# A change to a kernel

A Trainium2 kernel in Tile for eight cores. Each change is traced through the code before it is run; then its result is given, and at the end why.

## The inputs

From the reference program:

~~~python
kernel_name = 'mk_recurrent_d1_jaxref_r4_57ef6a'
~~~

The reference program's inputs, by name, type and shape, before any split over the cores:

~~~text
L0_attn_x: bfloat16 [4, 1024, 256]
L0_attn_Wq: bfloat16 [256, 1024]
L0_attn_bq: bfloat16 [1024]
L0_attn_Wkv: bfloat16 [256, 256]
L0_attn_bkv: bfloat16 [256]
L0_attn_Wo: bfloat16 [1024, 256]
L0_ffn_router_w: bfloat16 [256, 8]
L0_ffn_router_b: bfloat16 [8]
L0_ffn_w1: bfloat16 [8, 256, 1024]
L0_ffn_b1: bfloat16 [8, 1024]
L0_ffn_w2: bfloat16 [8, 1024, 256]
L0_ffn_b2: bfloat16 [8, 256]
~~~

## The kernel

This version passes the check below.

~~~python
import math
import ml_dtypes
import numpy as np
import concourse.bass as bass
import concourse.tile as tile
from concourse import libnrt, mybir
dt = mybir.dt
AF = mybir.ActivationFunctionType
ALU = mybir.AluOpType
AX = mybir.AxisListType
BF, F16, F32, I32, U32 = dt.bfloat16, dt.float16, dt.float32, dt.int32, dt.uint32
T, D, H, HD, E, FF = 1024, 256, 8, 128, 8, 1024
NB = T // 128
CAP = 512
SCALE = 1.0 / math.sqrt(HD)
NEG = -1.0e30
def input_shard_spec():
    return {"L0_attn_x": (("core_a", "core_b"), None, None)}
def _tables():
    pos = np.arange(T, dtype=np.float32)[:, None]
    inv = np.exp(-math.log(10000.0) * np.arange(0, HD, 2, dtype=np.float32) / HD).astype(np.float32)
    ang = pos * inv[None, :]
    pe = np.zeros((T, HD), np.float32)
    pe[:, 0::2] = np.sin(ang)
    pe[:, 1::2] = np.cos(ang)
    blk = pe.reshape(NB, 64, 2, HD).transpose(0, 2, 1, 3)
    pe_k = np.ascontiguousarray(blk.reshape(T, HD).T).astype(np.float16)
    pe_q = np.stack([np.ascontiguousarray(blk[:, h].reshape(512, HD).T) for h in range(2)]).astype(np.float16)
    r = np.arange(64)
    ktok = (2 * r[None, :] + np.arange(2)[:, None]).reshape(128)
    mask = np.zeros((2, 128, 192), np.float32)
    for h in range(2):
        m = np.where(ktok[None, :] > (2 * r + h)[:, None], NEG, 0.0)
        mask[h, :, 0:128] = np.concatenate([m, m])
        mask[h, :, 128:192] = m.T
    return pe_k, pe_q, mask.astype(ml_dtypes.bfloat16)
def kernel(tc, ins, outs):
    nc = tc.nc
    out = outs[0]
    x = ins["L0_attn_x"]
    pid = nc.partition_id()
    half = pid % 2
    pe_k_np, pe_q_np, mask_np = _tables()
    pe_k_d = nc.inline_tensor(pe_k_np, name="pe_k_table")
    pe_q_d = nc.inline_tensor(pe_q_np, name="pe_q_table")
    mask_d = nc.inline_tensor(mask_np, name="mask_table")
    with (
        tc.sbuf_pool(name="const", bufs=1) as cp,
        tc.sbuf_pool(name="work", bufs=2) as wp,
        tc.tile_pool(name="dr", bufs=1, space=bass.MemoryType.DRAM) as dp,
        tc.psum_pool(name="ps_v", bufs=3) as ps_v,
        tc.psum_pool(name="ps_t", bufs=1) as ps_t,
    ):
        V = nc.vector
        ps_s_cm = tc.psum_pool(name="ps_s", bufs=2)
        ps_s = ps_s_cm.__enter__()
        xk = cp.tile([128, NB, D], BF, name="xk", tag="ba")
        xv = x[0].rearrange("(g j r s) d -> g s r j d", g=2, r=64, s=2)
        for g in (1, 0):
            for s in range(2):
                eng = nc.sync if s == 0 else nc.scalar
                eng.dma_start(out=xk[64 * s:64 * s + 64, 4 * g:4 * g + 4, :], in_=xv[g, s])
        vec = cp.tile([128, 128], BF, name="vec")
        V.memset(vec[:], 0.0)
        wact = cp.tile([128, 1], F32, name="wact")
        V.memset(wact[:], 0.0)
        nc.scalar.activation(wact[:], wact[:], AF.Exp)
        wkv = cp.tile([128, 2, 256], BF, name="wkv")
        nc.sync.dma_start(out=wkv[:], in_=ins["L0_attn_Wkv"][:, :].rearrange("(k p) n -> p k n", p=128))
        wq = cp.tile([128, 2, 1024], BF, name="wq", tag="bb")
        nc.sync.dma_start(out=wq[:], in_=ins["L0_attn_Wq"][:, :].rearrange("(k p) n -> p k n", p=128))
        nc.scalar.dma_start(out=vec[0:8, :], in_=ins["L0_attn_bq"][:].rearrange("(a b) -> a b", b=128))
        nc.scalar.dma_start(out=vec[8:10, :], in_=ins["L0_attn_bkv"][:].rearrange("(a b) -> a b", b=128))
        nc.scalar.dma_start(out=vec[10:74, :], in_=ins["L0_ffn_b1"][:, :].rearrange("e (a b) -> (e a) b", b=128))
        nc.scalar.dma_start(out=vec[74:90, :], in_=ins["L0_ffn_b2"][:, :].rearrange("e (a b) -> (e a) b", b=128))
        peq = cp.tile([128, 512], F16, name="peq")
        nc.sync.dma_start(out=peq[:], in_=pe_q_d[bass.ds(half, 1)].rearrange("s p n -> (s p) n"))
        pek = cp.tile([128, T], F16, name="pek")
        nc.sync.dma_start(out=pek[:], in_=pe_k_d[:, :])
        xo = cp.tile([128, 4, D], BF, name="xo")
        nc.sync.dma_start(out=xo[:], in_=x[0].rearrange("(t p s) d -> s p t d", p=128, s=2)[bass.ds(half, 1)].rearrange("s p t d -> (s p) t d"))
        maskb = cp.tile([128, 192], BF, name="maskb")
        nc.sync.dma_start(out=maskb[:], in_=mask_d[bass.ds(half, 1)].rearrange("s p n -> (s p) n"))
        rw = cp.tile([128, 2, E], BF, name="rw")
        nc.sync.dma_start(out=rw[:], in_=ins["L0_ffn_router_w"][:, :].rearrange("(k p) e -> p k e", p=128))
        bvb = cp.tile([128, HD], BF, name="bvb")
        nc.sync.dma_start(out=bvb[:], in_=ins["L0_attn_bkv"][HD:2 * HD].partition_broadcast(128))
        rb = cp.tile([128, E], BF, name="rb")
        nc.sync.dma_start(out=rb[:], in_=ins["L0_ffn_router_b"][:].partition_broadcast(128))
        wo = cp.tile([128, H, D], BF, name="wo")
        w1 = cp.tile([128, E, 2, FF], BF, name="w1")
        w2 = cp.tile([128, E, 8, D], BF, name="w2")
        nc.sync.dma_start(out=wo[:], in_=ins["L0_attn_Wo"][:, :].rearrange("(h p) n -> p h n", p=128))
        for e in range(E):
            nc.sync.dma_start(out=w1[:, e], in_=ins["L0_ffn_w1"][e].rearrange("(k p) n -> p k n", p=128))
            nc.sync.dma_start(out=w2[:, e], in_=ins["L0_ffn_w2"][e].rearrange("(c p) n -> p c n", p=128))
        warm = cp.tile([128, 512], BF, name="warm")
        V.memset(warm[:], 0.0)
        wps0 = ps_t.tile([128, 512], F32, name="wps0", tag="pt")
        for i in range(26):
            nc.tensor.matmul(wps0[:], lhsT=warm[:, 0:128], rhs=warm[:], start=True, stop=True)
        mhalf = cp.tile([128, 12], F32, name="mhalf")
        nc.gpsimd.memset(mhalf[:], -0.5)
        id16 = cp.tile([128, 128], F16, name="id16")
        nc.gpsimd.memset(id16[:], 1.0)
        nc.gpsimd.affine_select(out=id16[:], in_=id16[:], pattern=[[-1, 128]], compare_op=ALU.is_equal, fill=0.0, base=0, channel_multiplier=1)
        idb = cp.tile([128, 128], BF, name="idb")
        V.tensor_copy(out=idb[:], in_=id16[:])
        mv = cp.tile([128, 12, 2], F32, name="mv")
        rstd = cp.tile([128, 12], F32, name="rstd")
        xn = cp.tile([128, NB, D], F16, name="xn", tag="bc")
        xno = cp.tile([128, 4, D], BF, name="xno")
        def ln_stats(src, base):
            for j in range(4):
                st = wp.tile([128, 6], F32, name="st", bufs=4)
                V.bn_stats(out=st[:], in_=src[:, j, :])
                V.bn_aggr(out=mv[:, base + j, :], in_=st[:])
            ve = wp.tile([128, 4], F32, name="ve")
            V.tensor_scalar(out=ve[:], in0=mv[:, base:base + 4, 1], scalar1=1e-5, scalar2=None, op0=ALU.add)
            nc.gpsimd.tensor_tensor(out=rstd[:, base:base + 4], in0=ve[:], in1=mhalf[:, base:base + 4], op=ALU.pow)
        def ln_apply(src, dst, base):
            for j in range(4):
                V.tensor_scalar(out=dst[:, j, :], in0=src[:, j, :], scalar1=mv[:, base + j, 0:1], scalar2=rstd[:, base + j:base + j + 1], op0=ALU.subtract, op1=ALU.mult)
        for g in (1, 0):
            ln_stats(xk[:, 4 * g:4 * g + 4, :], 4 * g)
        xnT = cp.tile([128, 2, T], F16, name="xnT", tag="bd")
        kT = cp.tile([128, T], F16, name="kT")
        v = cp.tile([128, NB, HD + 1], BF, name="v")
        nc.gpsimd.memset(v[:, :, HD:HD + 1], 1.0)
        vps = ps_v.tile([128, 128], BF, name="vps", tag="pv")
        nc.tensor.transpose(vps[:], vec[:], idb[:])
        vt = cp.tile([128, 128], F32, name="vt")
        ones = cp.tile([128, 128], BF, name="ones")
        nc.gpsimd.memset(ones[:], 1.0)
        maskT = cp.tile([128, H, 64], BF, name="maskT")
        nc.gpsimd.tensor_copy(out=maskT[:], in_=maskb[:, 128:192].unsqueeze(1).to_broadcast([128, H, 64]))
        q16 = cp.tile([128, NB, H, 64], F16, name="q16")
        h64 = half * 64
        def kproj(g):
            kp = ps_v.tile([128, 512], F32, name="kp", tag="pv")
            for k in range(2):
                nc.tensor.matmul(kp[:], lhsT=wkv[:, k, 0:128], rhs=xnT[:, k, 512 * g:512 * g + 512], start=(k == 0), stop=(k == 1))
            V.scalar_tensor_tensor(out=kT[:, 512 * g:512 * g + 512], in0=kp[:], scalar=vt[:, 8:9], in1=pek[:, 512 * g:512 * g + 512], op0=ALU.add, op1=ALU.add)
        def qproj(g, mode):
            for h2 in range(4):
                if mode == "pe":
                    qp = ps_s.tile([128, 2, 512], F32, name="qp", tag="sp")
                else:
                    qp = ps_v.tile([128, 2, 256], F32, name="qp", tag="pv")
                for a in range(2):
                    hd = 2 * h2 + a
                    act = mode == "pe" and a == 1
                    qv = qp[:, a, 0:256].rearrange("p (m c) -> p m c", c=64)
                    for k in range(2):
                        nc.tensor.matmul(qv, lhsT=wq[:, k, 128 * hd:128 * hd + 128], rhs=xnT[:, k, 512 * g:512 * g + 512].rearrange("p (m c) -> p m c", c=128)[:, :, bass.ds(h64, 64)], start=(k == 0), stop=(k == 1 and not act))
                    if act:
                        nc.tensor.matmul(qp[:, a, 0:256], lhsT=id16[:], rhs=peq[:, 256 * g:256 * g + 256], start=False, stop=True)
                        nc.scalar.activation(q16[:, 4 * g:4 * g + 4, hd, :], qv, AF.Identity, bias=vt[:, hd:hd + 1])
                    else:
                        V.scalar_tensor_tensor(out=q16[:, 4 * g:4 * g + 4, hd, :], in0=qv, scalar=vt[:, hd:hd + 1], in1=peq[:, 256 * g:256 * g + 256].rearrange("p (m c) -> p m c", c=64), op0=ALU.add, op1=ALU.add)
        def vproj(g):
            vp = ps_v.tile([128, 4, 128], F32, name="vp", tag="pv")
            for j in range(4):
                for k in range(2):
                    nc.tensor.matmul(vp[:, j, :], lhsT=xnT[:, k, 512 * g + 128 * j:512 * g + 128 * j + 128], rhs=wkv[:, k, 128:256], start=(k == 0), stop=(k == 1))
            V.tensor_tensor(out=v[:, 4 * g:4 * g + 4, 0:HD], in0=vp[:], in1=bvb[:].unsqueeze(1).to_broadcast([128, 4, HD]), op=ALU.add)
        for g in (1, 0):
            ln_apply(xk[:, 4 * g:4 * g + 4, :], xn[:, 4 * g:4 * g + 4, :], 4 * g)
            tp = ps_v.tile([128, 2, 512], F16, name="tp", tag="pv")
            for j in range(4):
                for k in range(2):
                    nc.tensor.transpose(tp[:, k, 128 * j:128 * j + 128], xn[:, 4 * g + j, 128 * k:128 * k + 128], id16[:])
            if g == 1:
                V.tensor_copy(out=vt[:], in_=vps[:])
            for k in range(2):
                eng = V.tensor_copy if k == 0 else nc.scalar.copy
                eng(xnT[:, k, 512 * g:512 * g + 512], tp[:, k, :])
            if g == 1:
                qproj(1, "pe")
        kproj(0)
        kproj(1)
        aT = cp.tile([128, 4, H, 128], BF, name="aT")
        s_sb = cp.tile([128, 4, D], BF, name="s_sb")
        rcall = cp.tile([128, 7, 4], F32, name="rcall")
        negc = cp.tile([128, 1], F32, name="negc")
        steps = []
        for m in range(NB - 1, 0, -1):
            js = list(range(m + 1))
            for i in range(0, m + 1, 2):
                steps.append((m, js[i:i + 2]))
        sidx = {m: [i for i, st_ in enumerate(steps) if st_[0] == m] for m in range(1, NB)}
        pts, pvs = {}, {}
        def scores(i):
            m, js = steps[i]
            sp = ps_s.tile([128, 2, 512], F32, name="sp")
            qv = q16[:, m, :, :].rearrange("p a c -> p (a c)")
            for a, j in enumerate(js):
                nc.tensor.matmul(sp[:, a, :], lhsT=kT[:, 128 * j:128 * j + 128], rhs=qv, start=True, stop=(j != m))
                if j == m:
                    nc.tensor.matmul(sp[:, a, :], lhsT=idb[:], rhs=maskT[:].rearrange("p a c -> p (a c)"), start=False, stop=True)
            if i == 0:
                cm = cp.tile([128, 1], BF, name="cm")
                V.tensor_reduce(out=cm[:], in_=sp[:, 0, :], op=ALU.max, axis=AX.X)
                cps = ps_t.tile([128, 1], F32, name="cps", tag="pt")
                nc.tensor.matmul(cps[:], lhsT=ones[:], rhs=cm[:], start=True, stop=True)
                V.tensor_scalar(out=negc[:], in0=cps[:], scalar1=-1.06 * SCALE / 128.0, scalar2=None, op0=ALU.mult)
            if js[0] == 0:
                pts[m] = wp.tile([128, NB, 512], BF, name="pt", tag="hh")
            n = len(js)
            nc.scalar.activation(pts[m][:, js[0]:js[0] + n, :], sp[:, 0:n, :], AF.Exp, bias=negc[:, 0:1], scale=SCALE)
        def values(m, u):
            p = u // 2
            if u % 2 == 0:
                pvs[m, p] = ps_v.tile([128, 2, HD + 1], F32, name=f"pv{p}", tag="pv")
            pv = pvs[m, p]
            for j in range(m + 1):
                nc.tensor.matmul(pv[:, u % 2, :], lhsT=pts[m][:, j, 128 * u:128 * u + 128], rhs=v[:, j, :], start=(j == 0), stop=(j == m))
            if u % 2 == 1:
                rc = rcall[:, m - 1, 2 * p:2 * p + 2]
                V.reciprocal(out=rc, in_=pv[:, :, HD])
                an = wp.tile([128, 2, HD], BF, name=f"an{p}", bufs=2)
                V.tensor_tensor(out=an[:], in0=pv[:, :, 0:HD], in1=rc.unsqueeze(2).to_broadcast([128, 2, HD]), op=ALU.mult)
                ans.setdefault(m, []).append(an)
        ans = {}
        def flush(m):
            tp = ps_t.tile([128, 4, 128], BF, name="atp", tag="pt")
            for u in range(4):
                nc.tensor.transpose(tp[:, u, :], ans[m][u // 2][:, u % 2, :], idb[:])
            t, q = m // 2, m % 2
            V.tensor_copy(out=aT[:, t, :, 64 * q:64 * q + 64], in_=tp[:].rearrange("p u (h c) -> p (u h) c", h=2))
        def exact_unit(m, hp, pT):
            n = 128 * (m + 1)
            sp = ps_s.tile([128, T], F32, name="spx", tag="sp")
            lhsT = q16[:, m, 2 * hp:2 * hp + 2, :].rearrange("p a c -> p (a c)")
            for c0 in range(0, n, 512):
                w = min(512, n - c0)
                nc.tensor.matmul(sp[:, c0:c0 + w], lhsT=lhsT, rhs=kT[:, c0:c0 + w], start=True, stop=(c0 + w != n))
            nc.tensor.matmul(sp[:, n - 128:n], lhsT=idb[:], rhs=maskb[:, 0:128], start=False, stop=True)
            nm = wp.tile([128, 1], F32, name="nm", bufs=4)
            V.tensor_reduce(out=nm[:], in_=sp[:, 0:n], op=ALU.max, axis=AX.X, negate=True)
            V.tensor_scalar(out=nm[:], in0=nm[:], scalar1=SCALE, scalar2=None, op0=ALU.mult)
            w = 1024 if m else 128
            pr = wp.tile([128, w], F16, name=f"pr{w}", tag="a1" if m else "pr", bufs=1 if m else 4)
            sm = wp.tile([128, 1], F32, name="sm", bufs=4)
            nc.scalar.activation(pr[:, 0:n], sp[:, 0:n], AF.Exp, bias=nm[:, 0:1], scale=SCALE, accum_out=sm[:])
            rc = wp.tile([128, 1], F32, name="rc", bufs=4)
            V.reciprocal(out=rc[:], in_=sm[:])
            V.tensor_scalar(out=pr[:, 0:n], in0=pr[:, 0:n], scalar1=rc[:, 0:1], scalar2=None, op0=ALU.mult)
            return pr
        def exact_t(m, hp, pr, pT):
            tp = ps_t.tile([128, NB, 128], F16, name="ptp", tag="pt")
            for j in range(m + 1):
                nc.tensor.transpose(tp[:, j, :], pr[:, 128 * j:128 * j + 128], id16[:])
            V.tensor_copy(out=pT[:, 0:m + 1, 128 * hp:128 * hp + 128], in_=tp[:, 0:m + 1, :])
        def exact_v(m, pT):
            ap_ = ps_v.tile([128, H, 64], F32, name="ap_", tag="pv")
            for j in range(m + 1):
                nc.tensor.matmul(ap_[:].rearrange("p h c -> p (h c)"), lhsT=v[:, j, 0:HD], rhs=pT[:, j, :], start=(j == 0), stop=(j == m))
            t, q = m // 2, m % 2
            V.tensor_copy(out=aT[:, t, :, 64 * q:64 * q + 64], in_=ap_[:])
        FB = {}
        def first_block(stage):
            if stage == 0:
                sp = ps_v.tile([128, 4, 128], F32, name="sp0", tag="pv")
                for u in range(4):
                    nc.tensor.matmul(sp[:, u, :], lhsT=q16[:, 0, 2 * u:2 * u + 2, :].rearrange("p a c -> p (a c)"), rhs=kT[:, 0:128], start=True, stop=False)
                    nc.tensor.matmul(sp[:, u, :], lhsT=idb[:], rhs=maskb[:, 0:128], start=False, stop=True)
                nm = cp.tile([128, 4], F32, name="nm0")
                V.tensor_reduce(out=nm[:], in_=sp[:], op=ALU.max, axis=AX.X, negate=True)
                V.tensor_scalar(out=nm[:], in0=nm[:], scalar1=SCALE, scalar2=None, op0=ALU.mult)
                pr = FB["pr"] = cp.tile([128, 4, 128], F16, name="pr0")
                sm = FB["sm"] = cp.tile([128, 4], F32, name="sm0")
                for u in range(4):
                    nc.scalar.activation(pr[:, u, :], sp[:, u, :], AF.Exp, bias=nm[:, u:u + 1], scale=SCALE, accum_out=sm[:, u:u + 1])
            elif stage == 1:
                pr, sm = FB["pr"], FB["sm"]
                rc = cp.tile([128, 4], F32, name="rc0")
                V.reciprocal(out=rc[:], in_=sm[:])
                V.tensor_tensor(out=pr[:], in0=pr[:], in1=rc[:].unsqueeze(2).to_broadcast([128, 4, 128]), op=ALU.mult)
            elif stage == 2:
                tp = ps_v.tile([128, 4, 128], F16, name="ptp0", tag="pv")
                for u in range(4):
                    nc.tensor.transpose(tp[:, u, :], FB["pr"][:, u, :], id16[:])
                V.tensor_copy(out=pT0[:, 0, :], in_=tp[:].rearrange("p u c -> p (u c)"))
            else:
                exact_v(0, pT0)
        def attn_exact(m):
            pT = cp.tile([128, NB, 512], F16, name="pT", tag="cs")
            for hp in range(4):
                exact_t(m, hp, exact_unit(m, hp, pT), pT)
            exact_v(m, pT)
        S4 = [128, 4, E]
        R = {}
        def router_a():
            R["tri"] = tri = cp.tile([128, 128], BF, name="tri")
            nc.gpsimd.affine_select(out=tri[:], in_=ones[:], pattern=[[1, 128]], compare_op=ALU.is_gt, fill=0.0, base=0, channel_multiplier=-1)
            R["io8"] = io8 = cp.tile([128, E], F32, name="io8")
            nc.gpsimd.iota(io8[:], pattern=[[1, E]], base=0, channel_multiplier=0, allow_small_or_imprecise_dtypes=True)
            R["iot"] = iot = cp.tile([128, T], F16, name="iot")
            nc.gpsimd.iota(iot[:], pattern=[[1, T]], base=0, channel_multiplier=0, allow_small_or_imprecise_dtypes=True)
            ln_stats(xo[:], 8)
            op_ = ps_v.tile([128, 2, 512], BF, name="op_", tag="pv")
            for t in range(4):
                for k in range(2):
                    nc.tensor.transpose(op_[:, k, 128 * t:128 * t + 128], xo[:, t, 128 * k:128 * k + 128], idb[:])
            xoT = cp.tile([128, 2, 512], BF, name="xoT", tag="fin")
            V.tensor_copy(out=xoT[:], in_=op_[:])
            rp = ps_v.tile([128, 5, E], F32, name="rp", tag="pv")
            for k in range(2):
                nc.tensor.matmul(rp[:, 4, :], lhsT=ones[:], rhs=rw[:, k, :], start=(k == 0), stop=(k == 1))
            for t in range(4):
                for k in range(2):
                    nc.tensor.matmul(rp[:, t, :], lhsT=xoT[:, k, 128 * t:128 * t + 128], rhs=rw[:, k, :], start=(k == 0), stop=(k == 1))
            rs_ = cp.tile([128, 5, E], F32, name="rs_")
            V.tensor_copy(out=rs_[:], in_=rp[:])
            lg = cp.tile(S4, F32, name="lg")
            tmp = cp.tile(S4, F32, name="tmp")
            V.tensor_tensor(out=tmp[:], in0=rs_[:, 4:5, :].to_broadcast(S4), in1=mv[:, 8:12, 0:1].to_broadcast(S4), op=ALU.mult)
            V.tensor_tensor(out=lg[:], in0=rs_[:, 0:4, :], in1=tmp[:], op=ALU.subtract)
            V.tensor_tensor(out=lg[:], in0=lg[:], in1=rstd[:, 8:12].unsqueeze(2).to_broadcast(S4), op=ALU.mult)
            V.tensor_tensor(out=lg[:], in0=lg[:], in1=rb[:].unsqueeze(1).to_broadcast(S4), op=ALU.add)
            R["mx"] = mx = cp.tile([128, 4, 8], F32, name="mx")
            ix = cp.tile([128, 4, 8], U32, name="ix")
            for t in range(4):
                V.max(out=mx[:, t, :], in_=lg[:, t, :])
                V.max_index(out=ix[:, t, :], in_max=mx[:, t, :], in_values=lg[:, t, :])
            ixf = cp.tile([128, 4, 2], F32, name="ixf")
            V.tensor_copy(out=ixf[:], in_=ix[:, :, 0:2])
            R["oh"] = oh = [cp.tile(S4, F32, name=f"oh{i}") for i in range(2)]
            for i in range(2):
                V.tensor_tensor(out=oh[i][:], in0=io8[:].unsqueeze(1).to_broadcast(S4), in1=ixf[:, :, i:i + 1].to_broadcast(S4), op=ALU.is_equal)
            R["keep"] = keep = cp.tile(S4, BF, name="keep")
            V.tensor_tensor(out=keep[:], in0=oh[0][:], in1=oh[1][:], op=ALU.add)
            ln_apply(xo[:], xno[:], 8)
        def router_b():
            keep, oh, tri = R["keep"], R["oh"], R["tri"]
            cpz = ps_v.tile([128, 5, E], F32, name="cpz", tag="pv")
            for t in range(4):
                for u in range(t):
                    nc.tensor.matmul(cpz[:, t, :], lhsT=ones[:], rhs=keep[:, u, :], start=(u == 0), stop=False)
                nc.tensor.matmul(cpz[:, t, :], lhsT=tri[:], rhs=keep[:, t, :], start=(t == 0), stop=True)
            for t in range(4):
                nc.tensor.matmul(cpz[:, 4, :], lhsT=ones[:], rhs=keep[:, t, :], start=(t == 0), stop=(t == 3))
            sc = [cp.tile([128, 16], F32, name=f"sc{i}") for i in range(4)]
            for i in range(4):
                nc.gpsimd.memset(sc[i][:], 0.0)
            V.tensor_copy(out=sc[0][:, 8:16], in_=cpz[:, 4, :])
            for i in range(3):
                V.tensor_tensor(out=sc[i + 1][:, 8:16], in0=sc[i][:, 8:16], in1=sc[i][:, 8 - (1 << i):16 - (1 << i)], op=ALU.add)
            R["ni"] = ni = cp.tile([128, 16], I32, name="ni")
            base = sc[3][:, 7:15]
            pos = cp.tile(S4, F32, name="pos")
            V.tensor_tensor(out=pos[:], in0=cpz[:, 0:4, :], in1=base.unsqueeze(1).to_broadcast(S4), op=ALU.add)
            R["pf"], R["si"] = [], []
            for i in range(2):
                V.tensor_tensor(out=oh[i][:], in0=oh[i][:], in1=pos[:], op=ALU.mult)
                pf = cp.tile([128, 4], F32, name=f"pf{i}")
                V.tensor_reduce(out=pf[:], in_=oh[i][:], op=ALU.add, axis=AX.X)
                si = cp.tile([128, 4], U32, name=f"si{i}")
                V.tensor_copy(out=si[:], in_=pf[:])
                R["pf"].append(pf)
                R["si"].append(si)
            sent = []
            for t in range(4):
                for i in range(2):
                    d = nc.gpsimd.indirect_dma_start(out=xdr[:, :], out_offset=bass.IndirectOffsetOnAxis(ap=R["si"][i][:, t:t + 1], axis=0), in_=xno[:, t, :], in_offset=None)
                    for p in sent:
                        tc.declare_no_dep(d.ins, p.ins, reason="the slots of all scatters are distinct rows")
                    sent.append(d)
            for i in range(2):
                nc.gpsimd.memset(yTe[i][:], 0.0)
            nc.gpsimd.memset(xsT[:, :, T:], 0.0)
            V.tensor_scalar(out=ni[:, 0:8], in0=sc[0][:, 8:16], scalar1=1.0, scalar2=None, op0=ALU.max)
            V.tensor_copy(out=ni[:, 8:16], in_=base)
            R["xg"] = xg = cp.tile([128, 8, D], BF, name="xg", tag="ba")
            rd = nc.sync.dma_start(out=xg[:], in_=xdr[:, :].rearrange("(c p) d -> p c d", p=128))
            for p in sent:
                tc.add_manual_dep(rd.ins, p.ins.name, mybir.DependencyInfo(mybir.DependencyClass.Sync, mybir.DependencyReason.DATA), reason="reads the rows of every scatter")
            mx = R["mx"]
            gd = cp.tile([128, 4], F32, name="gd")
            V.tensor_tensor(out=gd[:], in0=mx[:, :, 1], in1=mx[:, :, 0], op=ALU.subtract)
            ge = cp.tile([128, 4], F32, name="ge")
            nc.scalar.activation(ge[:], gd[:], AF.Exp)
            R["g"] = g = [cp.tile([128, 4], F32, name=f"g{i}") for i in range(2)]
            V.tensor_scalar(out=g[0][:], in0=ge[:], scalar1=1.0, scalar2=None, op0=ALU.add)
            V.reciprocal(out=g[0][:], in_=g[0][:])
            V.tensor_tensor(out=g[1][:], in0=g[0][:], in1=ge[:], op=ALU.mult)
        ct = cp.tile([128, 4, T], F16, name="ct", tag="ct")
        CS = {}
        def gate_rows(t):
            a1 = wp.tile([128, T], F16, name="a1", bufs=1)
            V.tensor_scalar(out=ct[:, t, :], in0=R["iot"][:], scalar1=R["pf"][0][:, t:t + 1], scalar2=R["g"][0][:, t:t + 1], op0=ALU.is_equal, op1=ALU.mult)
            V.tensor_scalar(out=a1[:], in0=R["iot"][:], scalar1=R["pf"][1][:, t:t + 1], scalar2=R["g"][1][:, t:t + 1], op0=ALU.is_equal, op1=ALU.mult)
            V.tensor_tensor(out=ct[:, t, :], in0=ct[:, t, :], in1=a1[:], op=ALU.add)
        def gate_cols(i):
            if i == 0:
                CS["cs"] = cp.tile([128, 8, 4, 128], F16, name="cs", tag="cs")
            cs = CS["cs"]
            tp = ps_v.tile([128, 2, 4, 128], F16, name="ctp", tag="pv")
            for a in range(2):
                for t in range(4):
                    nc.tensor.transpose(tp[:, a, t, :], ct[:, t, 256 * i + 128 * a:256 * i + 128 * a + 128], id16[:])
            V.tensor_copy(out=cs[:, 2 * i:2 * i + 2], in_=tp[:])
        xsT = cp.tile([128, 2, T + CAP], BF, name="xsT")
        yT = cp.tile([128, 2, T + CAP], BF, name="yT")
        def dispatch(i):
            tp = ps_v.tile([128, 2, 512], BF, name="xtp", tag="pv")
            for k in range(2):
                for c in range(4):
                    nc.tensor.transpose(tp[:, k, 128 * c:128 * c + 128], R["xg"][:, 4 * i + c, 128 * k:128 * k + 128], idb[:])
            for k in range(2):
                eng = V.tensor_copy if k == 0 else nc.scalar.copy
                eng(xsT[:, k, 512 * i:512 * i + 512], tp[:, k, :])
        engs = {"pe": nc.tensor, "act": nc.scalar, "dve": nc.vector}
        ET = {"pe": mybir.EngineType.PE, "act": mybir.EngineType.Activation, "dve": mybir.EngineType.DVE}
        regs, bases = {}, {}
        def load_counts():
            why = "counts are clamped to at least 1 and at most 512 tokens route to one expert"
            _, cv = nc.values_load_multi_w_load_instructions(R["ni"][0:1, 0:8], engines=list(ET.values()), min_val=1, max_val=CAP, skip_runtime_bounds_check_because=why)
            _, bv = nc.values_load_multi_w_load_instructions(R["ni"][0:1, 8:16], engines=list(ET.values()) + [mybir.EngineType.Pool], min_val=0, max_val=T, skip_runtime_bounds_check_because="prefix sums of the counts, which add up to 1024")
            for nm, eng in engs.items():
                for e0 in (0, 4):
                    rr_ = [eng.shape_register(e0 + i) for i in range(4)]
                    eng.move_shape(rr_, [[(1, cv[e0 + i])] for i in range(4)])
                    for i in range(4):
                        regs[nm, e0 + i] = rr_[i]
            for e in range(E):
                bases[e] = bv[e]
        def dyn(ap, nm, e):
            return ap.shape_from_register(regs[nm, e])
        hhs, xss, P = {}, {}, {}
        yTe = [cp.tile([128, 2, CAP], BF, name=f"yTe{i}") for i in range(2)]
        def up(e, c2):
            if c2 == 0:
                hhs[e] = wp.tile([128, 8, CAP], BF, name="hh", tag="hh")
                xss[e] = wp.tile([128, 2, CAP], BF, name="xs", bufs=3)
                eng = nc.gpsimd if e > 1 else V
                eng.tensor_copy(out=xss[e][:], in_=xsT[:, :, bass.ds(bases[e], CAP)])
            hh = hhs[e]
            for a in range(2):
                c = 2 * c2 + a
                hp = P["h"].tile([128, CAP], F32, name="hp", tag="hp")
                for k in range(2):
                    nc.tensor.matmul(dyn(hp[:], "pe", e), lhsT=w1[:, e, k, 128 * c:128 * c + 128], rhs=dyn(xss[e][:, k, :], "pe", e), start=(k == 0), stop=(k == 1))
                b = vt[:, 10 + 8 * e + c:11 + 8 * e + c]
                if a == 0:
                    nc.scalar.activation(dyn(hh[:, c, :], "act", e), dyn(hp[:], "act", e), AF.Relu, bias=b)
                else:
                    V.tensor_scalar(out=dyn(hh[:, c, :], "dve", e), in0=dyn(hp[:], "dve", e), scalar1=b, scalar2=0.0, op0=ALU.add, op1=ALU.max)
        yps = {}
        def down(e, k, hf):
            if hf == 0:
                yps[e, k] = ps_v.tile([128, CAP], F32, name="yp", tag="pv")
            yp = yps[e, k]
            for c in range(4 * hf, 4 * hf + 4):
                nc.tensor.matmul(dyn(yp[:], "pe", e), lhsT=w2[:, e, c, 128 * k:128 * k + 128], rhs=dyn(hhs[e][:, c, :], "pe", e), start=(c == 0), stop=(c == 7))
            if hf == 1:
                b = vt[:, 74 + 2 * e + k:75 + 2 * e + k]
                if k == 0:
                    nc.scalar.activation(dyn(yTe[e % 2][:, k, :], "act", e), dyn(yp[:], "act", e), AF.Identity, bias=b)
                else:
                    V.tensor_scalar(out=dyn(yTe[e % 2][:, k, :], "dve", e), in0=dyn(yp[:], "dve", e), scalar1=b, scalar2=None, op0=ALU.add)
                    V.tensor_copy(out=yT[:, :, bass.ds(bases[e], CAP)], in_=yTe[e % 2][:])
        xdr = dp.tile([T, D], BF, name="xdr")
        for i in sidx[7]:
            scores(i)
            if i == 1:
                vproj(0)
                router_a()
            if i == 2:
                qproj(0, "dve")
                vproj(1)
        pT0 = cp.tile([128, 1, 512], F16, name="pT0")
        for m in range(NB - 1, 0, -1):
            nxt = list(sidx[m - 1]) if m > 1 else []
            for u in range(4):
                if nxt and (u == 0 or len(nxt) >= 4 - u):
                    scores(nxt.pop(0))
                values(m, u)
                if u == 1 and m + 1 in ans:
                    flush(m + 1)
                if m == 7 and u == 0:
                    router_b()
                if m == 6 and u < 2:
                    first_block(u)
                if m == 5 and u < 2:
                    first_block(2 + u)
                if m == 3:
                    gate_rows(u)
            for i in nxt:
                scores(i)
        flush(1)
        rr = cp.tile([128, 2], F32, name="rr")
        rcv = rcall[:].rearrange("p m u -> p (m u)")
        V.tensor_reduce(out=rr[:, 0:1], in_=rcv, op=ALU.min, axis=AX.X)
        V.tensor_reduce(out=rr[:, 1:2], in_=rcv, op=ALU.max, axis=AX.X)
        okt = cp.tile([128, 2], F32, name="okt")
        V.tensor_scalar(out=okt[:, 0:1], in0=rr[:, 0:1], scalar1=1e-35, scalar2=None, op0=ALU.is_ge)
        V.tensor_scalar(out=okt[:, 1:2], in0=rr[:, 1:2], scalar1=1e25, scalar2=None, op0=ALU.is_le)
        okb = cp.tile([128, 1], BF, name="okb")
        V.tensor_tensor(out=okb[:], in0=okt[:, 0:1], in1=okt[:, 1:2], op=ALU.mult)
        okp = ps_t.tile([128, 1], F32, name="okp", tag="pt")
        nc.tensor.matmul(okp[:], lhsT=ones[:], rhs=okb[:], start=True, stop=True)
        bad = cp.tile([128, 1], I32, name="bad")
        V.tensor_scalar(out=bad[:], in0=okp[:], scalar1=127.5, scalar2=None, op0=ALU.is_lt)
        def proj(t):
            wps = ps_v.tile([128, D], F32, name="wps", tag="pv")
            for hd in range(H):
                nc.tensor.matmul(wps[:], lhsT=aT[:, t, hd, :], rhs=wo[:, hd, :], start=(hd == 0), stop=(hd == H - 1))
            nc.scalar.mul(s_sb[:, t, :], wps[:], 0.5)
        flag = nc.values_load(bad[0:1, 0:1], min_val=0, max_val=1)
        with tc.If(flag > 0, preferred_fallthrough_block=False):
            for m in range(NB - 1, 0, -1):
                attn_exact(m)
        ps_s_cm.__exit__(None, None, None)
        ps_h_cm = tc.psum_pool(name="ps_h", bufs=4)
        P["h"] = ps_h_cm.__enter__()
        load_counts()
        dispatch(0)
        dispatch(1)
        recv = [cp.tile([128, 8, D], BF, name=f"recv{t}", tag="b"+"abcd"[t]) for t in range(4)]
        for r in recv:
            nc.gpsimd.memset(r[:], 0.0)
        for c2 in range(4):
            up(0, c2)
        for e in range(E):
            for c2 in range(4):
                if e + 1 < E:
                    up(e + 1, c2)
                down(e, c2 // 2, c2 % 2)
            if e < 4:
                proj(3 - e)
            else:
                gate_cols(e - 4)
        yr = cp.tile([128, 8, D], BF, name="yr")
        for i in range(4):
            tp = ps_v.tile([128, 2, D], BF, name="ytp", tag="pv")
            for a in range(2):
                for k in range(2):
                    nc.tensor.transpose(tp[:, a, 128 * k:128 * k + 128], yT[:, k, 256 * i + 128 * a:256 * i + 128 * a + 128], idb[:])
            if i % 2 == 0:
                V.tensor_copy(out=yr[:, 2 * i:2 * i + 2, :], in_=tp[:])
            else:
                nc.scalar.copy(yr[:, 2 * i:2 * i + 2, :], tp[:])
        fin = cp.tile([128, 4, D], BF, name="fin", tag="fin")
        ov = out[:, :, :].rearrange("b (t p s) d -> t p b (s d)", t=4, s=2)
        for t in (3, 2, 1, 0):
            o2 = P["h"].tile([128, D], F32, name="o2", tag="hp")
            o = o2[:]
            for c in range(8):
                nc.tensor.matmul(o, lhsT=CS["cs"][:, c, t, :], rhs=yr[:, c, :], start=(c == 0), stop=(c == 7))
            th = wp.tile([128, D], F32, name="th")
            nc.scalar.activation(th[:], o, AF.Tanh, scale=0.5)
            u = wp.tile([128, D], F32, name="u")
            V.scalar_tensor_tensor(out=u[:], in0=th[:], scalar=1.0, in1=o, op0=ALU.add, op1=ALU.mult)
            V.tensor_tensor(out=u[:], in0=u[:], in1=s_sb[:, t, :], op=ALU.mult)
            V.tensor_tensor(out=fin[:, t, :], in0=u[:], in1=xo[:, t, :], op=ALU.add)
        with tc.collective(replica_groups=[list(range(8))], shared_outs=[r[:] for r in recv], sems=4) as cc:
            for arm in tc.SwitchCoreId([mybir.EngineType.Pool], n=256):
                rank = arm.logical % 8
                phys = [libnrt.logical_to_physical_core_id(arm.logical - rank + r, arm.node_id_4, trn_type="TRN2") for r in range(8)]
                masks = [libnrt.get_dma_mask_from_physical(p, phys[0]) for p in phys]
                root = libnrt.PhysicalAddress.from_phys(phys[0])
                for t in (3, 2, 1, 0):
                    cc.remote_dma(recv[t][:, rank, :], fin[:, t, :], remote_sem=cc.sems[t], pid=root.pnc, routing_id=root.rid, dma_engine_mask=masks[rank])
                if rank == 0:
                    for t in (3, 2, 1, 0):
                        cc.wait_inc(cc.sems[t], sum(m.bit_count() for m in masks), acquire=[recv[t][:]])
        for t in (3, 2, 1, 0):
            nc.sync.dma_start(out=ov[t], in_=recv[t][:].rearrange("p (b s) d -> p b (s d)", s=2))
        ps_h_cm.__exit__(None, None, None)
~~~

## The check

Each version is built for the chip and then run in the instruction-level simulator with its race detector on. The run must end, and the outputs must be finite and agree with the reference within bounds. A version can fail by a data race, a semaphore race, a deadlock, NaN or inf, wrong values, a read of memory that it has not written, or a refusal by the build. The simulator fills memory that was never written with NaN and refuses most reads of bytes that still belong to an earlier tile. Tile gives a tile its slot at its first write; tiles of one tag take their slots in the order in which the code first writes them, while other ready work may be reordered; a deadlock over slots is found when the kernel is built.

## Change 1, to the kernel above

~~~diff
--- before.py
+++ after.py
@@ -32,7 +32,7 @@
     for h in range(2):
         m = np.where(ktok[None, :] > (2 * r + h)[:, None], NEG, 0.0)
         mask[h, :, 0:128] = np.concatenate([m, m])
-        mask[h, :, 128:192] = m.T
+        mask[h, :, 128:192] = np.where(m.T < 0, 0.0, 1.0)
     return pe_k, pe_q, mask.astype(ml_dtypes.bfloat16)
 def kernel(tc, ins, outs):
     nc = tc.nc
@@ -118,9 +118,9 @@
             ve = wp.tile([128, 4], F32, name="ve")
             V.tensor_scalar(out=ve[:], in0=mv[:, base:base + 4, 1], scalar1=1e-5, scalar2=None, op0=ALU.add)
             nc.gpsimd.tensor_tensor(out=rstd[:, base:base + 4], in0=ve[:], in1=mhalf[:, base:base + 4], op=ALU.pow)
-        def ln_apply(src, dst, base):
+        def ln_apply(src, dst, base, eng=V):
             for j in range(4):
-                V.tensor_scalar(out=dst[:, j, :], in0=src[:, j, :], scalar1=mv[:, base + j, 0:1], scalar2=rstd[:, base + j:base + j + 1], op0=ALU.subtract, op1=ALU.mult)
+                eng.tensor_scalar(out=dst[:, j, :], in0=src[:, j, :], scalar1=mv[:, base + j, 0:1], scalar2=rstd[:, base + j:base + j + 1], op0=ALU.subtract, op1=ALU.mult)
         for g in (1, 0):
             ln_stats(xk[:, 4 * g:4 * g + 4, :], 4 * g)
         xnT = cp.tile([128, 2, T], F16, name="xnT", tag="bd")
@@ -179,7 +179,7 @@
                 qproj(1, "pe")
         kproj(0)
         kproj(1)
-        aT = cp.tile([128, 4, H, 128], BF, name="aT")
+        aT = cp.tile([128, H, NB, 64], BF, name="aT")
         s_sb = cp.tile([128, 4, D], BF, name="s_sb")
         rcall = cp.tile([128, 7, 4], F32, name="rcall")
         negc = cp.tile([128, 1], F32, name="negc")
@@ -195,9 +195,7 @@
             sp = ps_s.tile([128, 2, 512], F32, name="sp")
             qv = q16[:, m, :, :].rearrange("p a c -> p (a c)")
             for a, j in enumerate(js):
-                nc.tensor.matmul(sp[:, a, :], lhsT=kT[:, 128 * j:128 * j + 128], rhs=qv, start=True, stop=(j != m))
-                if j == m:
-                    nc.tensor.matmul(sp[:, a, :], lhsT=idb[:], rhs=maskT[:].rearrange("p a c -> p (a c)"), start=False, stop=True)
+                nc.tensor.matmul(sp[:, a, :], lhsT=kT[:, 128 * j:128 * j + 128], rhs=qv, start=True, stop=True)
             if i == 0:
                 cm = cp.tile([128, 1], BF, name="cm")
                 V.tensor_reduce(out=cm[:], in_=sp[:, 0, :], op=ALU.max, axis=AX.X)
@@ -208,6 +206,8 @@
                 pts[m] = wp.tile([128, NB, 512], BF, name="pt", tag="hh")
             n = len(js)
             nc.scalar.activation(pts[m][:, js[0]:js[0] + n, :], sp[:, 0:n, :], AF.Exp, bias=negc[:, 0:1], scale=SCALE)
+            if js[-1] == m:
+                nc.gpsimd.tensor_tensor(out=pts[m][:, m, :], in0=pts[m][:, m, :], in1=maskT[:].rearrange("p a c -> p (a c)"), op=ALU.mult)
         def values(m, u):
             p = u // 2
             if u % 2 == 0:
@@ -226,38 +226,11 @@
             tp = ps_t.tile([128, 4, 128], BF, name="atp", tag="pt")
             for u in range(4):
                 nc.tensor.transpose(tp[:, u, :], ans[m][u // 2][:, u % 2, :], idb[:])
-            t, q = m // 2, m % 2
-            V.tensor_copy(out=aT[:, t, :, 64 * q:64 * q + 64], in_=tp[:].rearrange("p u (h c) -> p (u h) c", h=2))
-        def exact_unit(m, hp, pT):
-            n = 128 * (m + 1)
-            sp = ps_s.tile([128, T], F32, name="spx", tag="sp")
-            lhsT = q16[:, m, 2 * hp:2 * hp + 2, :].rearrange("p a c -> p (a c)")
-            for c0 in range(0, n, 512):
-                w = min(512, n - c0)
-                nc.tensor.matmul(sp[:, c0:c0 + w], lhsT=lhsT, rhs=kT[:, c0:c0 + w], start=True, stop=(c0 + w != n))
-            nc.tensor.matmul(sp[:, n - 128:n], lhsT=idb[:], rhs=maskb[:, 0:128], start=False, stop=True)
-            nm = wp.tile([128, 1], F32, name="nm", bufs=4)
-            V.tensor_reduce(out=nm[:], in_=sp[:, 0:n], op=ALU.max, axis=AX.X, negate=True)
-            V.tensor_scalar(out=nm[:], in0=nm[:], scalar1=SCALE, scalar2=None, op0=ALU.mult)
-            w = 1024 if m else 128
-            pr = wp.tile([128, w], F16, name=f"pr{w}", tag="a1" if m else "pr", bufs=1 if m else 4)
-            sm = wp.tile([128, 1], F32, name="sm", bufs=4)
-            nc.scalar.activation(pr[:, 0:n], sp[:, 0:n], AF.Exp, bias=nm[:, 0:1], scale=SCALE, accum_out=sm[:])
-            rc = wp.tile([128, 1], F32, name="rc", bufs=4)
-            V.reciprocal(out=rc[:], in_=sm[:])
-            V.tensor_scalar(out=pr[:, 0:n], in0=pr[:, 0:n], scalar1=rc[:, 0:1], scalar2=None, op0=ALU.mult)
-            return pr
-        def exact_t(m, hp, pr, pT):
-            tp = ps_t.tile([128, NB, 128], F16, name="ptp", tag="pt")
-            for j in range(m + 1):
-                nc.tensor.transpose(tp[:, j, :], pr[:, 128 * j:128 * j + 128], id16[:])
-            V.tensor_copy(out=pT[:, 0:m + 1, 128 * hp:128 * hp + 128], in_=tp[:, 0:m + 1, :])
-        def exact_v(m, pT):
+            V.tensor_copy(out=aT[:, :, m, :], in_=tp[:].rearrange("p u (h c) -> p (u h) c", h=2))
+        def exact_v0(pT):
             ap_ = ps_v.tile([128, H, 64], F32, name="ap_", tag="pv")
-            for j in range(m + 1):
-                nc.tensor.matmul(ap_[:].rearrange("p h c -> p (h c)"), lhsT=v[:, j, 0:HD], rhs=pT[:, j, :], start=(j == 0), stop=(j == m))
-            t, q = m // 2, m % 2
-            V.tensor_copy(out=aT[:, t, :, 64 * q:64 * q + 64], in_=ap_[:])
+            nc.tensor.matmul(ap_[:].rearrange("p h c -> p (h c)"), lhsT=v[:, 0, 0:HD], rhs=pT[:, 0, :], start=True, stop=True)
+            V.tensor_copy(out=aT[:, :, 0, :], in_=ap_[:])
         FB = {}
         def first_block(stage):
             if stage == 0:
@@ -283,12 +256,44 @@
                     nc.tensor.transpose(tp[:, u, :], FB["pr"][:, u, :], id16[:])
                 V.tensor_copy(out=pT0[:, 0, :], in_=tp[:].rearrange("p u c -> p (u c)"))
             else:
-                exact_v(0, pT0)
-        def attn_exact(m):
+                exact_v0(pT0)
+        def attn_exact_all():
             pT = cp.tile([128, NB, 512], F16, name="pT", tag="cs")
-            for hp in range(4):
-                exact_t(m, hp, exact_unit(m, hp, pT), pT)
-            exact_v(m, pT)
+            slide = cp.tile([128, 15, 128], BF, name="slide", tag="bd")
+            nc.gpsimd.memset(slide[:, 0:7, :], 0.0)
+            nc.gpsimd.tensor_copy(out=slide[:, 7, :], in_=maskb[:, 0:128])
+            nc.gpsimd.memset(slide[:, 8:15, :], NEG)
+            sv = slide[:].rearrange("p b c -> p (b c)")
+            with tc.For_i(1, NB) as m:
+                for hp in range(4):
+                    sps = []
+                    mx2 = wp.tile([128, 2], F32, name="mx2")
+                    for a in range(2):
+                        sp = P["h"].tile([128, 512], F32, name="spx", tag="hp")
+                        lhsT = q16[:, bass.ds(m, 1), 2 * hp:2 * hp + 2, :].rearrange("p m a c -> p (m a c)")
+                        nc.tensor.matmul(sp[:], lhsT=lhsT, rhs=kT[:, 512 * a:512 * a + 512], start=True, stop=False)
+                        nc.tensor.matmul(sp[:], lhsT=idb[:], rhs=sv[:, bass.ds((7 - m) * 128 + 512 * a, 512)], start=False, stop=True)
+                        V.tensor_reduce(out=mx2[:, a:a + 1], in_=sp[:], op=ALU.max, axis=AX.X)
+                        sps.append(sp)
+                    nm = wp.tile([128, 1], F32, name="nm")
+                    V.tensor_reduce(out=nm[:], in_=mx2[:], op=ALU.max, axis=AX.X, negate=True)
+                    V.tensor_scalar(out=nm[:], in0=nm[:], scalar1=SCALE, scalar2=None, op0=ALU.mult)
+                    pr = wp.tile([128, T], F16, name="pr", tag="a1", bufs=1)
+                    sm = wp.tile([128, 2], F32, name="sm")
+                    for a in range(2):
+                        nc.scalar.activation(pr[:, 512 * a:512 * a + 512], sps[a][:], AF.Exp, bias=nm[:, 0:1], scale=SCALE, accum_out=sm[:, a:a + 1])
+                    rc = wp.tile([128, 1], F32, name="rc")
+                    V.tensor_reduce(out=rc[:], in_=sm[:], op=ALU.add, axis=AX.X)
+                    V.reciprocal(out=rc[:], in_=rc[:])
+                    V.tensor_scalar(out=pr[:], in0=pr[:], scalar1=rc[:, 0:1], scalar2=None, op0=ALU.mult)
+                    tp = ps_t.tile([128, NB, 128], F16, name="ptp", tag="pt")
+                    for j in range(NB):
+                        nc.tensor.transpose(tp[:, j, :], pr[:, 128 * j:128 * j + 128], id16[:])
+                    V.tensor_copy(out=pT[:, :, 128 * hp:128 * hp + 128], in_=tp[:])
+                ap_ = ps_v.tile([128, 512], F32, name="apx", tag="pv")
+                for j in range(NB):
+                    nc.tensor.matmul(ap_[:], lhsT=v[:, j, 0:HD], rhs=pT[:, j, :], start=(j == 0), stop=(j == NB - 1))
+                V.tensor_copy(out=aT[:, :, bass.ds(m, 1), :].rearrange("p h m c -> p h (m c)"), in_=ap_[:].rearrange("p (h c) -> p h c", c=64))
         S4 = [128, 4, E]
         R = {}
         def router_a():
@@ -304,7 +309,7 @@
                 for k in range(2):
                     nc.tensor.transpose(op_[:, k, 128 * t:128 * t + 128], xo[:, t, 128 * k:128 * k + 128], idb[:])
             xoT = cp.tile([128, 2, 512], BF, name="xoT", tag="fin")
-            V.tensor_copy(out=xoT[:], in_=op_[:])
+            nc.scalar.copy(xoT[:], op_[:])
             rp = ps_v.tile([128, 5, E], F32, name="rp", tag="pv")
             for k in range(2):
                 nc.tensor.matmul(rp[:, 4, :], lhsT=ones[:], rhs=rw[:, k, :], start=(k == 0), stop=(k == 1))
@@ -331,7 +336,7 @@
                 V.tensor_tensor(out=oh[i][:], in0=io8[:].unsqueeze(1).to_broadcast(S4), in1=ixf[:, :, i:i + 1].to_broadcast(S4), op=ALU.is_equal)
             R["keep"] = keep = cp.tile(S4, BF, name="keep")
             V.tensor_tensor(out=keep[:], in0=oh[0][:], in1=oh[1][:], op=ALU.add)
-            ln_apply(xo[:], xno[:], 8)
+            ln_apply(xo[:], xno[:], 8, nc.gpsimd)
         def router_b():
             keep, oh, tri = R["keep"], R["oh"], R["tri"]
             cpz = ps_v.tile([128, 5, E], F32, name="cpz", tag="pv")
@@ -386,6 +391,7 @@
             V.reciprocal(out=g[0][:], in_=g[0][:])
             V.tensor_tensor(out=g[1][:], in0=g[0][:], in1=ge[:], op=ALU.mult)
         ct = cp.tile([128, 4, T], F16, name="ct", tag="ct")
+        CS = {}
         CS = {}
         def gate_rows(t):
             a1 = wp.tile([128, T], F16, name="a1", bufs=1)
@@ -489,6 +495,7 @@
                     gate_rows(u)
             for i in nxt:
                 scores(i)
+        load_counts()
         flush(1)
         rr = cp.tile([128, 2], F32, name="rr")
         rcv = rcall[:].rearrange("p m u -> p (m u)")
@@ -506,16 +513,11 @@
         def proj(t):
             wps = ps_v.tile([128, D], F32, name="wps", tag="pv")
             for hd in range(H):
-                nc.tensor.matmul(wps[:], lhsT=aT[:, t, hd, :], rhs=wo[:, hd, :], start=(hd == 0), stop=(hd == H - 1))
+                nc.tensor.matmul(wps[:], lhsT=aT[:, hd, 2 * t:2 * t + 2, :].rearrange("p m c -> p (m c)"), rhs=wo[:, hd, :], start=(hd == 0), stop=(hd == H - 1))
             nc.scalar.mul(s_sb[:, t, :], wps[:], 0.5)
-        flag = nc.values_load(bad[0:1, 0:1], min_val=0, max_val=1)
-        with tc.If(flag > 0, preferred_fallthrough_block=False):
-            for m in range(NB - 1, 0, -1):
-                attn_exact(m)
         ps_s_cm.__exit__(None, None, None)
         ps_h_cm = tc.psum_pool(name="ps_h", bufs=4)
         P["h"] = ps_h_cm.__enter__()
-        load_counts()
         dispatch(0)
         dispatch(1)
         recv = [cp.tile([128, 8, D], BF, name=f"recv{t}", tag="b"+"abcd"[t]) for t in range(4)]
@@ -528,9 +530,13 @@
                 if e + 1 < E:
                     up(e + 1, c2)
                 down(e, c2 // 2, c2 % 2)
-            if e < 4:
-                proj(3 - e)
-            else:
+            if e == 1:
+                flag = nc.values_load(bad[0:1, 0:1], min_val=0, max_val=1)
+                with tc.If(flag > 0, preferred_fallthrough_block=False):
+                    attn_exact_all()
+            if 2 <= e < 6:
+                proj(5 - e)
+            if e >= 4:
                 gate_cols(e - 4)
         yr = cp.tile([128, 8, D], BF, name="yr")
         for i in range(4):
~~~

### Trace

1. Hunks in order.
 - Mask table: columns 128:192 become 0/1 instead of NEG/0, feeding `maskb` and `maskT`.
 - `ln_apply` takes an engine.
 - `aT` becomes `[128, H, NB, 64]`.
 - `scores` drops the mask matmul and adds a Pool multiply on `pts[m][:, m, :]`.
 - `flush` and `exact_v0` use the new `aT` indices. `exact_unit`, `exact_t` and `exact_v` go.
 - `attn_exact_all` is new: tiles `pT` (tag "cs"), `slide` (tag "bd"), `mx2`, `nm`, `pr` (tag "a1"), `sm`, `rc`, PSUM tags "hp", "pt", "pv", and a dynamic loop over m.
 - `xoT` is copied by ScalarE; `xno` is computed on Pool.
 - `CS = {}` is doubled.
 - `load_counts()` moves ahead of `flush(1)`.
 - `proj` uses the new `aT` indices. The `If` moves to the end of trip e == 1, `proj` to e = 2..5, and `gate_cols` stays at e = 4..7.

2. Mask values. `np.where(m.T < 0, 0.0, 1.0)` has shape (128, 64): key token on partitions, query on columns, as `maskT` needs. The multiply in `scores` falls after the exp of the step whose last j equals m. For m = 7 that is js = [6, 7], for m = 6 js = [6], for m = 1 js = [0, 1]. Each block is multiplied once. Both operands are SBUF, so the rule that Pool cannot reach PSUM is kept. `values` reads `pts[m]` afterwards and Tile orders it. The first maximum uses step 0 (m = 7, j = 0), which never had a mask.

3. Could an unmasked diagonal reach inf, giving inf * 0? The bias is -1.06*SCALE/128 times the sum over partitions of the block-0 maxima. The exponent would have to pass about 88 on masked entries alone. These scores come from the same q and k distribution as the unmasked ones, and nothing printed suggests such a spread. This remains a small risk only.

4. `aT`. `flush(m)` writes `aT[:, :, m, :]` from (u h) = 8 heads by 64 columns; `exact_v0` writes m = 0. `proj(t)` reads `aT[:, hd, 2 * t:2 * t + 2, :]`, two adjacent runs of 64, which is the old `64 * q` layout. For t = 3 the blocks are 6 and 7; for t = 0 they are 0 and 1. `proj(5 - e)` gives 3, 2, 1, 0 for e = 2..5. All four `s_sb` slots are written before the output loop. This closes.

5. Engine moves. `nc.scalar.copy(xoT[:], op_[:])` reads BF PSUM, which ScalarE may do at element alignment. `ln_apply` on Pool reads `xo`, `mv` and `rstd` from SBUF with two F32 pointer scalars. Each core works on its own 16 partitions, and the scatters wait on `xno` through Tile.

6. `load_counts()` reads `R["ni"]`. `router_b`, called at m == 7, u == 0, wrote `ni[:, 0:8]` and `ni[:, 8:16]`. The read follows, so it is defined. The registers now stay live across the `If` and its loop. The Trainium skill does not say how many registers there are, so this stays open. The doubled `CS = {}` is harmless because `gate_cols` fills it later.

7. Indices in the dynamic loop, m = 1..7. The slice of `sv` starts at (7 - m)*128 + 512*a. For m = 1, a = 1 this is 768 + 512 = 1280, ending at 1792 <= 1920. For m = 7, a = 0 it is 0. Key block j meets slide block 7 - m + j: below 7 (zero) for j < m, 7 (triangle) at j = m, above 7 (NEG) for j > m. For m = 4, j = 4 meets block 7. The mask is right. Each matmul pair writes 512 F32, one bank.

8. PSUM inside the `If`. "hp" has 4 buffers, and `sps` holds two. "pt" has one buffer with `ptp` of 8*128*2 = 2048 bytes. "pv" has three. `P["h"]` is open at e == 1. At that point up(2) and down(1) are traced in full, so no `yp` tile is half used. This closes.

9. SBUF tags inside the `If`. `pT` takes "cs" in the bufs=1 pool `cp`. Its partner `CS["cs"]` is first written in `gate_cols(0)` at e = 4, after the `If`, and `pT` has no later reader. That order closes. `pr` shares "a1" with the tiles of `gate_rows`, whose last use is at m == 3, so that closes too.

10. `slide` takes "bd", also in `cp` with one slot. Which tiles share it? `xnT` has tag="bd", and `recv` uses `tag="b"+"abcd"[t]`, so recv[3] is "bd" as well. Size is no trouble: 15*128*2 = 3840 bytes against 4096 for the others. The question is the order of first writes.

11. First writes of "bd" in code order:
 - `xnT`, in the LN group loop.
 - recv[3], in `for r in recv: nc.gpsimd.memset(r[:], 0.0)`, which stands after `dispatch(1)` and before `up(0, c2)`.
 - `slide`, in `nc.gpsimd.memset(slide[:, 0:7, :], 0.0)`, reached at the end of trip e == 1.
 In the old code the `If` stood before the memsets and used no "bd" tile; here it stands after them.

12. When does recv[3] release the slot? Its accessors include the memset, the `wait_inc` acquire, and finally `nc.sync.dma_start(out=ov[t], in_=recv[t]...)`. A release depends on all accessors, so it comes after that last DMA.

13. Does that DMA depend on `slide`? The remote writes read `fin[:, 3, :]`. That reads `s_sb[:, 3, :]` from `proj(3)`, which reads `aT` blocks 6 and 7. `attn_exact_all` writes those through `aT[:, :, bass.ds(m, 1), :]`, after matmuls that read `sv`, a view of `slide`. The `If` is also one scheduling unit, so `proj` cannot go before it. The chain is: slide waits for recv[3]'s release, which waits for the output DMA, fin, s_sb, `proj`, the `If`, and `slide`. It is a closed cycle.

14. Could the runtime flag being 0 save it? Slots are assigned when the scheduler orders the traced program, and the body is traced and scheduled whichever way the branch goes. Could `slide` go before recv[3]? Tiles of one tag are first written in code order, so recv[3] holds the slot first. Neither escape is open.

15. Rival outcomes. A refusal while tracing (register-held `lhsT` offset, `(7 - m)` as an expression) would come earlier, but no printed line shows one. Wrong values from the mask or the `aT` layout closed in steps 2, 4 and 7. The cycle of step 13 holds on every schedule and is met at build, so the forecast is a deadlock over the single "bd" slot.

Verdict before the run: it deadlocks (chance of passing: 4 in 100).

### Result

The version deadlocked.

~~~text
concourse.bass_interp.DeadlockException: Deadlock detected!
Tile slide_1177 (needed by I-1175, BassTileConditionalBlock from kernel.py::535) is waiting for a slot of tag 'bd' of pool 'const' (bufs=1); all of that tag's slots are held by recv3_1009.
Tile xs_1533 (needed by I-1534, InstTensorCopy from kernel.py::444) is waiting for a slot of tag 'xs' (without tag= or offset=, a tile's tag is its name) of pool 'work' (bufs=3); all of that tag's slots are held by xs_1324, xs_1390, xs_1456.
If the tiles on a line above must be live at the same time, raise bufs= for their tag or give some of them another tag.
Core 0, ins I-1327, InstMatmult from kernel.py::450 deadlocked waiting for instruction I-1289, InstMatmult from kernel.py::274 to start in instruction I-1327
Core 0, ins I-1328, InstMatmult from kernel.py::450 deadlocked waiting for instruction I-1327, InstMatmult from kernel.py::450 to start in instruction I-1328
Core 0, ins I-1328, InstMatmult from kernel.py::450 deadlocked waiting for instruction I-1289, InstMatmult from kernel.py::274 to start in instruction I-1328
Core 0, ins I-1329, InstActivation from kernel.py::453 deadlocked waiting for instruction I-1328, InstMatmult from kernel.py::450 to complete in instruction I-1329
Core 0, ins I-1329, InstActivation from kernel.py::453 deadlocked waiting for instruction I-1289, InstMatmult from kernel.py::274 to start in instruction I-1329
Core 0, ins I-1331, InstMatmult from kernel.py::450 deadlocked waiting for instruction I-1327, InstMatmult from kernel.py::450 to start in instruction I-1331
Core 0, ins I-1333, InstTensorScalarPtr from kernel.py::455 deadlocked waiting for instruction I-1332, InstMatmult from kernel.py::450 to complete in instruction I-1333
Core 0, ins I-1333, InstTensorScalarPtr from kernel.py::455 deadlocked waiting for instruction I-1327, InstM
~~~

## Trying a fix

Steps 11 to 13 found this fault. `slide_1177`, needed by the conditional block I-1175, waits for the one slot of 'bd', held by `recv3_1009`. The `xs_1533` line and the `InstMatmult` lines follow from it; the message is cut. `slide` needs a slot that no `recv` tile holds; its own costs 3840 bytes per partition.

~~~diff
--- before.py
+++ after.py
@@ -260,5 +260,5 @@
         def attn_exact_all():
             pT = cp.tile([128, NB, 512], F16, name="pT", tag="cs")
-            slide = cp.tile([128, 15, 128], BF, name="slide", tag="bd")
+            slide = cp.tile([128, 15, 128], BF, name="slide")
             nc.gpsimd.memset(slide[:, 0:7, :], 0.0)
             nc.gpsimd.tensor_copy(out=slide[:, 7, :], in_=maskb[:, 0:128])
~~~

Without `tag="bd"` the tile's tag is its name, so `slide` waits for no other tile, and `recv[3]` waits only for `xnT`, whose readers precede the `If`. The printed tiles add up to roughly 193 KiB per partition, near 197 with `slide`, against about 208 usable. What remains is a fault hidden behind scheduling: registers live across the `If` and its loop, or the detector at the new mask multiply. A pass is more likely than not. Chance of passing: 77 in 100.

The patched version passed the check.

The run confirms that the shared slot was the fault and that `slide` fits in a slot of its own. It does not confirm the total of roughly 193 KiB, and the patched version was not run on a chip. The patch cures the fault for the check and gives up only the sharing, 3840 bytes per partition. `tag="yr"` would be another place: `yr`, 4096 bytes, is first written after the loop. No run tested that.

## Why change 1 failed

The deciding rule is the check's stated slot rule, which the message bears out: a tile takes its slot at its first write, in code order within a tag. The slot comes free only after the holder's last access. The message prints one of the two waits; the other, from `recv[3]` back to the `If`, is read from the code. Before the change, no tile of the `If` body had tag "bd".

On a chip. The build stops while the instructions are being ordered, so no program exists and nothing reaches a chip.

The trace in hindsight. The forecast of a deadlock was right, by the right cause. Steps 10 to 13 decided it and hold: the shared tag, the code order of first writes, and the chain from the output DMA back to the `If`. Step 14 correctly closed both escapes.

Step 3 rested on a guess about the score spread, and step 6 left the register count open. The deadlock settled neither. The patched version keeps those lines and passed, so neither tripped the check there.

To carry over. When code moves or is added that first writes a tile of a one-slot tag, list that tag's first writes in the new code order. Check that no access to an earlier holder depends on that code.
